# A change to a kernel

A Trainium2 kernel in raw Bass. Each change is traced through the code before it is run; then its result is given, and at the end why.

## The inputs

The reference program's inputs, by name, type and shape:

~~~text
x: float32 [4, 256, 128]
ctx_1024: float32 [4, 256, 128]
L0_attn_Wq: float32 [128, 128]
L0_attn_Wk: float32 [128, 128]
L0_attn_Wv: float32 [128, 128]
L0_attn_Wo: float32 [128, 128]
L0_xattn_W_kv: float32 [128, 256]
L0_xattn_W_q: float32 [128, 128]
L0_xattn_W_proj: float32 [128, 128]
L0_xattn_b_proj: float32 [128]
L0_ffn_gate_w: float32 [128, 8]
L0_ffn_w1: float32 [8, 128, 512]
L0_ffn_b1: float32 [8, 512]
L0_ffn_w2: float32 [8, 512, 128]
L0_ffn_b2: float32 [8, 128]
~~~

## The kernel

This version passes the check below. Parts that the changes do not touch are left out, as marked.

~~~python
from contextlib import ExitStack
import concourse.bass as bass
from concourse import mybir
ALU = mybir.AluOpType
ACT = mybir.ActivationFunctionType
AX_X = mybir.AxisListType.X
F32 = mybir.dt.float32
BF16 = mybir.dt.bfloat16
U32 = mybir.dt.uint32
NB, S, D = 4, 256, 128
P = 128
NT = S // P
NH, HD = 16, 8
NG, GH = 4, 4
NE, TOPK, FF = 8, 2, 512
NC = FF // P
NPART = 3
ROWS = 96
MAXROW = 96
VW = 32
SCALE = float(HD) ** -0.5
EPS = 1e-5
NHID = 4
UP_EARLY = 8
MASKED = -2.0 ** 100
FFN_STEPS = ((-11, "u0"), (-10, "u1"), (-9, "u2"), (-8, "u3"), (-4, "u4"), (-3, "u5"), (-2, "u6"), (-1, "u7"),
# ... lines 27 to 29 left out
LAG = 11
NJOB = 2 * NB
GRP_UNITS = (3, 4)
def plan():
    extra = {}
    def put(half, *step):
        extra.setdefault(half, []).append(step)
    start = [("ln_stats", 0, 0), ("ln_apply", 0, 0), ("ln_turn", 0, 0), ("ln_stats", 0, 1),
             ("ln_stats", 0, 2), ("ln_stats", 0, 3), ("ln_apply", 0, 1), ("init_stack", 0, 0), ("qk_self", 0, 0),
             ("ln_turn", 0, 1), ("constants", 0, 0), ("stack_write", 0, 0), ("stack_read", 0, 0),
             ("ln_apply", 0, 2), ("ln_apply", 0, 3), ("qk_self", 0, 1),
             ("ln_turn", 0, 2), ("ln_turn", 0, 3), ("ctx_turn", 1, 0), ("ctx_turn", 1, 1), ("ctx_turn", 1, 2),
             ("ctx_turn", 1, 3), ("init_v", 0, 0),
             ("init_stack", 0, 1), ("stack_write", 0, 1), ("stack_read", 0, 1), ("v_self", 0, 0), ("init_v", 0, 1)]
    for b in (2, 3):
        n = 8 * b - 16
        put(n + 1, "qk_self", 0, b)
        put(n + 7, "init_stack", 0, b)
        put(n + 9, "stack_write", 0, b)
        put(n + 11, "stack_read", 0, b)
        put(n + 13, "init_v", 0, b)
    for b in range(1, NB):
        put(8 * b + 1, "v_self", 0, b)
    for j in range(NJOB):
# ... lines 54 to 61 left out
        put(m + 3, "ln_apply", s + 1, b)
        put(m + 4, "ln_turn", s + 1, b)
        if s == 0:
            put(m - 2, "k_cross", 1, b)
            put(m + 3, "stack_write_k", 1, b)
            put(m + 3, "v_cross", 1, b)
            put(m + 4, "stack_read_k", 1, b)
            put(m + 5, "q_cross", 1, b)
            put(m + 5, "stack_write", 1, b)
            put(m + 7, "stack_read", 1, b)
# ... lines 72 to 75 left out
    last = 2 * NG * NJOB + LAG
    for half, names in FFN_STEPS:
# ... lines 78 to 86 left out
    for half in range(last + 24):
        units = []
        for kind, m in (("scores_max", half), ("scores_exp", half - LAG)):
# ... lines 90 to 95 left out
        if 0 <= n < NJOB * NG:
            order.append(("values", *divmod(n // NG, NB), n % NG, h))
        order += extra.get(half, [])
    uses = {"ln_turn": 1, "qk_self": 2, "v_self": 1, "ctx_turn": 1, "k_cross": 1, "v_cross": 1, "q_cross": 1,
            "max_rows": 1, "o_turn": 2, "o_back": 1, "o_proj": 1, "route": 1}
    count, total, steps = [0, 0], 0, []
    a_unit = b_unit = 0
    norms = {}
    for kind, s, b, *g in order:
        misc = []
        for _ in range(uses.get(kind, 0)):
            bank = total % 2
            count[bank] += 1
            misc.append((bank, count[bank]))
# ... lines 110 to 121 left out
def a_units_until(job):
    return sum(NG * GRP_UNITS[j // NB] for j in range(job + 1))
def b_units_until(group):
    return sum(GRP_UNITS[n // (NG * NB)] for n in range(group + 1))
def build(nc, x, ctx_in, w_self, w_cross, b_proj, rope, gate_w, w1_biases, w2, out):
    steps, a_total, b_total = plan()
    use = {(st["kind"], st["s"], st["b"]): st["misc"] for st in steps if st["misc"]}
    scratch = nc.dram_tensor("scratch", [2, NB, 2, NPART, P, S], BF16).ap()
    with ExitStack() as ctx:
        def sb(name, shape, dt=F32):
            return ctx.enter_context(nc.sbuf_tensor(name, shape, dt))
        def sem(name):
            return ctx.enter_context(nc.semaphore(name))
        def sems(name, n=NB):
            return [sem(f"{name}{i}") for i in range(n)]
        res = sb("res", [P, NB, NT, D])
        ctx_tok = sb("ctx_tok", [P, NB, NT, D])
        wS = sb("wS", [P, 6, D])
        wC = sb("wC", [P, 4, D])
        gate_sb = sb("gate_sb", [P, NE])
        rope_sb = sb("rope_sb", [P, 2, S])
# ... lines 143 to 147 left out
        ones = sb("ones", [P, P])
# ... lines 149 to 154 left out
        xnT = sb("xnT", [P, NB, S])
        ctxT = sb("ctxT", [P, NB, S])
        rot = sb("rot", [P, 2, 2, 2, S])
        kc = sb("kc", [P, 2, S])
        hid = sb("hid", [P, NHID, NC, S])
        parts = hid[:, 0:3].rearrange("p n c t -> p (n c t)").bitcast(BF16).rearrange(
            "p (b w i t) -> p b w i t", b=NB, w=2, i=NPART)
        stackQ = sb("stackQ", [MAXROW + 2, NB, NH, S], BF16)
        stackK = sb("stackK", [MAXROW + 2, NB, NH, S], BF16)
        V = sb("V", [P, NB, NT, NH, VW])
        negmax = sb("negmax", [P, NB, NH, NT])
        maxT = sb("maxT", [NT * NH, NB, 2, P], BF16)
        E = sb("E", [P, 3, GH, NT, S])
# ... lines 168 to 175 left out
        NW = 6
        w1s = sb("w1s", [P, NW, FF + NC])
        w2s = sb("w2s", [P, NW, NC, D])
        psA = ctx.enter_context(nc.psum_tensor("psA", [P, 2, 512], F32))
        psB = ctx.enter_context(nc.psum_tensor("psB", [P, 2, 512], F32))
        psV = ctx.enter_context(nc.psum_tensor("psV", [P, 2, 512], F32))
        psM = ctx.enter_context(nc.psum_tensor("psM", [P, 2, 512], F32))
        def up_bank(q):
            if q < UP_EARLY:
                return psA[:, q % 2]
            return (psA[:, 0], psA[:, 1], psB[:, 0], psB[:, 1])[(q - UP_EARLY) % 4]
        def sum_bank(b):
            return psV[:, b % 2]
        x_in, ctx_loaded = sems("x_in"), sem("ctx_loaded")
        wS_in, wC_in, rope_in = sem("wS_in"), sem("wC_in"), sem("rope_in")
        gate_in, bproj_in = sem("gate_in"), sem("bproj_in")
        ident_set, consts, stack_init, v_init = sem("ident_set"), sem("consts"), sems("stack_init"), sem("v_init")
        misc_full, misc_taken = sems("misc_full", 2), sems("misc_taken", 2)
        var_ready, rstd_ready, xn_ready = sem("var_ready"), sem("rstd_ready"), sem("xn_ready")
        parts_self, parts_k, parts_q = sems("parts_self"), sems("parts_k"), sems("parts_q")
        scr_q, scr_k, part_written = sems("scr_q"), sems("scr_k"), sems("part_written", NB * NPART)
        q_in, k_in, maxrow_in = sems("q_in"), sems("k_in"), sems("maxrow_in")
        a_full, a_taken = sem("a_full"), sem("a_taken")
        b_full, b_taken = sem("b_full"), sem("b_taken")
        v_full, v_taken = sem("v_full"), sem("v_taken")
# ... lines 201 to 211 left out
        def _(sp):
            for b in range(NB):
                sp.dma_start(res[:, b], x[b].rearrange("(t p) d -> p t d", p=P)).then_inc(x_in[b], 16)
                if b == 0:
                    sp.dma_start(wS[:, :, :], w_self).then_inc(wS_in, 16)
                    sp.dma_start(rope_sb[:, :, :], rope).then_inc(rope_in, 16)
            sp.dma_start(ctx_tok[:, :, :, :],
                         ctx_in.rearrange("b (t p) d -> p (b t) d", p=P)).then_inc(ctx_loaded, 16)
            sp.dma_start(wC[:, :, :], w_cross).then_inc(wC_in, 16)
            sp.dma_start(gate_sb[:, :], gate_w).then_inc(gate_in, 16)
            sp.dma_start(bproj[:, :], b_proj.partition_broadcast(P)).then_inc(bproj_in, 16)
            def write_parts(s, b, which, done):
                sp.dma_start(scratch[s, b, which].rearrange("i p t -> p i t"), parts[:, b, which]).then_inc(done, 16)
            def write_both(b, i):
                sp.dma_start(scratch[0, b, :, i].rearrange("w p t -> p w t"), parts[:, b, :, i]).then_inc(
                    part_written[b * NPART + i], 16)
            def read_q(s, b, i):
                r = i * NPART * HD
                src = scratch[s, b, 0, i]
                thrice = bass.AP(src.tensor, src.offset, [[0, NPART], [NH * S, HD], [1, NH * S]])
                sp.dma_start(stackQ[r:r + NPART * HD, b], thrice).then_inc(q_in[b], 16)
            def read_k(s, b):
                for i in range(NPART):
                    r = i * NPART * HD
                    sp.dma_start(stackK[r:r + NPART * HD, b],
                                 scratch[s, b, 1].rearrange("i (d h) t -> (i d) h t", h=NH)).then_inc(k_in[b], 16)
            for st in steps:
                kind, s, b = st["kind"], st["s"], st["b"]
                if kind == "stack_write" and s == 0:
                    for i in range(NPART):
                        sp.wait_ge(parts_self[b], i + 1)
                        write_both(b, i)
                if kind == "stack_read" and s == 0:
                    sp.wait_ge(stack_init[b], 2)
                    for i in range(NPART - 1):
                        sp.wait_ge(part_written[b * NPART + i], 16)
                        read_q(s, b, i)
                    sp.wait_ge(part_written[b * NPART + NPART - 1], 16)
                    read_k(s, b)
                    read_q(s, b, NPART - 1)
                if kind == "stack_write_k":
                    sp.wait_ge(parts_k[b], NPART)
                    write_parts(s, b, 1, scr_k[b])
                if kind == "stack_read_k":
                    sp.wait_ge(b_full, b_units_until(NG * (b + 1) - 1))
                    sp.wait_ge(scr_k[b], 16)
                    read_k(s, b)
                if kind == "stack_write" and s == 1:
                    sp.wait_ge(parts_q[b], 1)
                    write_parts(s, b, 0, scr_q[b])
                if kind == "stack_read" and s == 1:
                    sp.wait_ge(scr_q[b], 16)
                    for i in range(NPART):
                        read_q(s, b, i)
                if kind == "max_rows":
                    sp.wait_ge(misc_taken[st["misc"][0][0]], st["misc"][0][1])
                    for i in range(2):
                        sp.dma_start(stackQ[MAXROW + i:MAXROW + i + 1, b].rearrange("o h (t q) -> o (h t) q", t=NT),
# ... lines 270 to 288 left out
        def _(pool):
            own = [0]
            def then(ins):
                own[0] += 1
                ins.then_inc(pool_own, 1)
                pool.wait_ge(pool_own, own[0])
            def split(src, dst, ready):
                pool.tensor_copy(dst[:, :, 0], src).then_inc(ready, 1)
                pool.wait_ge(ready, 1)
                then(pool.tensor_tensor(src, src, dst[:, :, 0], ALU.subtract))
                pool.tensor_copy(dst[:, :, 1], src).then_inc(ready, 1)
                pool.wait_ge(ready, 2)
                pool.tensor_tensor(dst[:, :, 2], src, dst[:, :, 1], ALU.subtract).then_inc(ready, 1)
            def constants():
                pool.memset(euler[:, :], 2.718281828459045).then_inc(consts, 1)
                then(pool.memset(ident16[:, :], 0.0))
                pool.affine_select(out=ident16[:, :], in_=ident16[:, :], compare_op=ALU.not_equal, fill=1.0, base=0,
                                   pattern=[[-1, P]], channel_multiplier=1).then_inc(consts, 1)
                for m, sign in ((mask16, 1), (mask16T, -1)):
                    then(pool.memset(m[:, :, :], 0.0))
                    pool.affine_select(out=m[:, :, :], in_=m[:, :, :], compare_op=ALU.is_ge, fill=MASKED, base=0,
                                       pattern=[[0, GH], [-sign, P]], channel_multiplier=sign).then_inc(consts, 1)
            pool.memset(ones[:, :], 1.0).then_inc(consts, 1)
            then(pool.memset(neg_half[:, :], -0.5))
            then(pool.memset(ident[:, :], 0.0))
            pool.affine_select(out=ident[:, :], in_=ident[:, :], compare_op=ALU.not_equal, fill=1.0, base=0,
                               pattern=[[-1, P]], channel_multiplier=1).then_inc(ident_set, 1)
            def init_v(b):
                then(pool.memset(V[:, b], 0.0))
                pool.memset(V[:, b, :, :, HD:HD + 1], 1.0).then_inc(v_init, 1)
                pool.wait_ge(v_init, b + 1)
            def init_stack(b):
                pool.memset(stackQ[0:ROWS, b].bitcast(F32), 0.0).then_inc(stack_init[b], 1)
                pool.memset(stackK[:, b].bitcast(F32), ONES16).then_inc(stack_init[b], 1)
            def rsqrt_var(n, b):
                pool.wait_ge(var_ready, n + 1)
                then(pool.tensor_scalar(rstd[:, b, :], mv[:, b, :, 1], EPS, None, ALU.add))
                pool.tensor_tensor(rstd[:, b, :], rstd[:, b, :], neg_half[:, :], ALU.pow).then_inc(rstd_ready, 1)
                pool.wait_ge(rstd_ready, n + 1)
            for st in steps:
                kind, s, b, g, misc = st["kind"], st["s"], st["b"], st["g"], st["misc"]
                if kind == "ln_stats":
                    rsqrt_var(st["norm"], b)
                if kind == "constants":
                    constants()
                if kind == "init_v":
                    init_v(b)
                if kind == "init_stack":
                    init_stack(b)
                if kind == "qk_self" and b >= 2:
                    for bank, k in misc:
                        pool.wait_ge(misc_taken[bank], k)
                    cs, sn = rot[:, b % 2, 0], rot[:, b % 2, 1]
                    then(pool.tensor_tensor(cs, cs, sn, ALU.add))
                    split(cs, parts[:, b], parts_self[b])
                if kind == "q_cross":
                    if b == 0:
                        pool.wait_ge(bproj_in, 16)
                    pool.wait_ge(xn_ready, NB + b + 1)
                    pool.tensor_tensor(res[:, b], res[:, b],
                                       bproj[:, :].rearrange("p (o d) -> p o d", o=1).to_broadcast([P, NT, D]),
                                       ALU.add).then_inc(bias_added, 1)
                if kind == "k_cross":
                    bank, k = misc[0]
                    pool.wait_ge(misc_taken[bank], k)
                    kk = kc[:, b % 2:b % 2 + 1]
                    split(kk, parts[:, b, 1:2], parts_k[b])
                if kind == "route":
                    bank, k = misc[0]
                    pool.wait_ge(misc_taken[bank], k)
                    pool.tensor_tensor(small[:, b, 1], euler[:, :], small[:, b, 0], ALU.pow).then_inc(probs_ready, 1)
                if kind == "moe_up" and s == 0 and g == 0:
# ... lines 361 to 366 left out
        def _(dve):
            own = [0]
            def then(ins):
                own[0] += 1
                ins.then_inc(dve_own, 1)
                dve.wait_ge(dve_own, own[0])
            def split(src, dst, ready):
                dve.tensor_copy(dst[:, :, 0], src).then_inc(ready, 1)
                dve.wait_ge(ready, 1)
                then(dve.tensor_tensor(src, src, dst[:, :, 0], ALU.subtract))
                dve.tensor_copy(dst[:, :, 1], src).then_inc(ready, 1)
                dve.wait_ge(ready, 2)
                dve.tensor_tensor(dst[:, :, 2], src, dst[:, :, 1], ALU.subtract).then_inc(ready, 1)
            for st in steps:
                kind, s, b, g, misc, unit = st["kind"], st["s"], st["b"], st["g"], st["misc"], st["unit"]
                job = s * NB + b
# ... lines 383 to 398 left out
                if kind == "qk_self":
                    if b == 0:
                        dve.wait_ge(rope_in, 16)
                    for i, (bank, k) in enumerate(misc):
                        dve.wait_ge(misc_full[bank], k)
                        table = rope_sb[:, i:i + 1, :].to_broadcast([P, 2, S])
                        dve.tensor_tensor(rot[:, b % 2, i], psM[:, bank].rearrange("p (a t) -> p a t", a=2), table,
                                          ALU.mult).then_inc(misc_taken[bank], 1)
                    if b < 2:
                        for bank, k in misc:
                            dve.wait_ge(misc_taken[bank], k)
                        cs = rot[:, b % 2, 0]
                        then(dve.tensor_tensor(cs, cs, rot[:, b % 2, 1], ALU.add))
                        split(cs, parts[:, b], parts_self[b])
                if kind == "q_cross":
                    bank, k = misc[0]
                    dve.wait_ge(misc_full[bank], k)
                    qq, dst = rot[:, b % 2, 0, 0], parts[:, b, 0]
                    then(dve.tensor_copy(dst[:, 0], psM[:, bank, 0:S]))
# ... lines 418 to 483 left out
                if kind == "moe_up" and 2 * (b * TOPK + s) + g < UP_EARLY:
                    n = b * TOPK + s
                    q = 2 * n + g
                    if q == 0:
                        for i in range(NB):
                            dve.wait_ge(scr_q[i], 16)
                            dve.wait_ge(scr_k[i], 16)
                    dve.wait_ge(up_full, q + 1)
                    dve.tensor_copy(hid[:, n % NHID, 2 * g:2 * g + 2, :],
                                    up_bank(q).rearrange("p (c t) -> p c t", c=2)).then_inc(up_taken, 1)
# ... lines 494 to 498 left out
        def _(act):
            for st in steps:
# ... lines 501 to 514 left out
                if kind in ("v_self", "v_cross"):
                    bank, k = misc[0]
                    act.wait_ge(misc_full[bank], k)
                    if kind == "v_self":
                        act.wait_ge(v_init, b + 1)
                    else:
                        act.wait_ge(v_full, NG * (b + 1))
                    act.activation(V[:, b, :, :, 0:HD],
                                   psM[:, bank, 0:S].rearrange("p (t h d) -> p t h d", t=NT, h=NH),
                                   ACT.Copy).then_inc(misc_taken[bank], 1)
                if kind == "k_cross":
                    bank, k = misc[0]
# ... lines 527 to 572 left out
        def _(pe):
            def misc_free(bank, k):
                if k > 1:
                    pe.wait_ge(misc_taken[bank], k - 1)
            def taken(kind, s, b):
                for bank, k in use[(kind, s, b)]:
                    pe.wait_ge(misc_taken[bank], k)
            def turn(src, bank):
                for t in range(NT):
                    last = pe.transpose(psM[:, bank, t * P:(t + 1) * P], src[:, t, :], ident[:, :])
                return last
            for st in steps:
# ... lines 585 to 589 left out
                if kind == "ln_turn":
                    if s == 0 and b == 0:
                        pe.wait_ge(ident_set, 1)
                    pe.wait_ge(xn_ready, st["norm"] + 1)
                    turn(xn[:, b], bank).then_inc(misc_full[bank], 1)
                if kind == "qk_self":
                    if b == 0:
                        pe.wait_ge(wS_in, 16)
                    taken("ln_turn", 0, b)
                    for i, (bank, k) in enumerate(misc):
                        misc_free(bank, k)
                        for a in range(2):
                            last = pe.matmul(psM[:, bank, a * S:(a + 1) * S], wS[:, 2 * i + a, :], xnT[:, b, :],
                                             start=True, stop=True)
                        last.then_inc(misc_full[bank], 1)
                if kind == "v_self":
                    for t in range(NT):
                        last = pe.matmul(psM[:, bank, t * P:(t + 1) * P], xnT[:, b, t * P:(t + 1) * P], wS[:, 4, :],
                                         start=True, stop=True)
                    last.then_inc(misc_full[bank], 1)
                if kind == "ctx_turn":
                    if b == 0:
# ... lines 612 to 628 left out
                if kind == "scores_max":
                    u, bank = st["u"], unit % 2
                    if unit == 0:
                        pe.wait_ge(consts, 5)
                    if g == 0 and u == 0:
                        pe.wait_ge(q_in[b], 16 * NPART * (s + 1))
                        pe.wait_ge(k_in[b], 16 * NPART * (s + 1))
                    if unit >= 2:
                        pe.wait_ge(a_taken, unit - 1)
                    if s == 0 and u == 0:
                        heads, t, keys = range(g * GH, (g + 1) * GH), 0, P
# ... lines 640 to 655 left out
                if kind == "scores_exp":
# ... lines 657 to 665 left out
                    else:
                        heads, t, q0 = range(g * GH + 2 * (u % 2), g * GH + 2 * (u % 2) + 2), u // 2, 0
                    n = S - q0
                    for i, h in enumerate(heads):
                        last = pe.matmul(psB[:, bank, i * n:(i + 1) * n], stackK[:, b, h, t * P:(t + 1) * P],
                                         stackQ[:, b, h, q0:S], start=(s == 1 or i == 0), stop=(s == 1),
                                         skip_group_check=True)
# ... lines 673 to 677 left out
                if kind == "values":
                    grp, t = job * NG + g, st["u"]
                    if t == 0:
                        if grp >= 2:
                            pe.wait_ge(v_taken, grp - 1)
                        if g == 0:
                            taken("v_self" if s == 0 else "v_cross", s, b)
                        pe.wait_ge(b_taken, b_units_until(grp))
                    q0 = P if s == 0 and t == 1 else 0
                    for i in range(GH):
                        last = pe.matmul(psV[i * VW:(i + 1) * VW, grp % 2, q0:S], V[:, b, t, g * GH + i, :],
                                         E[:, grp % 3, i, t, q0:S], start=(t == 0), stop=(t == 1),
                                         skip_group_check=True, tile_position=(0, i * VW))
                    if t == 1:
# ... lines 692 to 700 left out
                if kind == "o_back":
                    taken("o_turn", s, b)
                    turn(oN[:, job % 2], bank).then_inc(misc_full[bank], 1)
                if kind == "o_proj":
                    taken("o_back", s, b)
                    w = wS[:, 5, :] if s == 0 else wC[:, 3, :]
                    for t in range(NT):
                        last = pe.matmul(psM[:, bank, t * P:(t + 1) * P], oNT[:, job % 2, t * P:(t + 1) * P], w,
                                         start=True, stop=True)
# ... lines 710 to 755 left out
                                             w2s[:, n % NW, c, :], start=False,
                                             stop=(s == TOPK - 1 and c == NC - 1), skip_group_check=True)
                    last.then_inc(down_done, 1)
ONES16 = 1.0 + 0x3F80 * 2.0 ** -23
def kernel(x, ctx_1024, L0_attn_Wq, L0_attn_Wk, L0_attn_Wv, L0_attn_Wo, L0_xattn_W_kv, L0_xattn_W_q,
           L0_xattn_W_proj, L0_xattn_b_proj, L0_ffn_gate_w, L0_ffn_w1, L0_ffn_b1, L0_ffn_w2, L0_ffn_b2):
    import numpy as np
    import concourse.bacc as bacc
    from concourse.bass_utils import run_bass_kernel_spmd as run
    by_dim = np.arange(NH * HD).reshape(NH, HD).T.reshape(-1)
    turned = np.roll(np.arange(NH * HD).reshape(NH, HD), HD // 2, axis=1).T.reshape(-1)
    wq, wk = np.asarray(L0_attn_Wq), np.asarray(L0_attn_Wk)
    w_self = np.stack([wq[by_dim].T, wk[by_dim].T, wq[turned].T, wk[turned].T,
                       np.asarray(L0_attn_Wv).T, np.asarray(L0_attn_Wo).T], axis=1)
    kv = np.asarray(L0_xattn_W_kv)
    w_cross = np.stack([np.asarray(L0_xattn_W_q)[:, by_dim], kv[:, :D][:, by_dim], kv[:, D:],
                        np.asarray(L0_xattn_W_proj)], axis=1)
    freq = np.float32(1.0) / np.float32(10000.0) ** (np.arange(0, HD, 2, dtype=np.float32) / np.float32(HD))
    angle = np.outer(np.arange(S, dtype=np.float32), freq.astype(np.float32)).astype(np.float32)
    angle = np.concatenate([angle, angle], axis=1).T
    sign = np.where(np.arange(HD) < HD // 2, -1.0, 1.0).astype(np.float32)[:, None]
    rope = np.stack([np.repeat(np.cos(angle), NH, axis=0), np.repeat(np.sin(angle) * sign, NH, axis=0)], axis=1)
    b1_chunks = np.asarray(L0_ffn_b1).reshape(NE, NC, P).transpose(0, 2, 1)
    w1_biases = np.concatenate([np.asarray(L0_ffn_w1), b1_chunks], axis=2)
    w2_bias = np.concatenate([np.asarray(L0_ffn_w2), np.asarray(L0_ffn_b2)[:, None]], axis=1)
    arrays = {
        "x_dram": x, "ctx_dram": ctx_1024, "w_self_dram": w_self, "w_cross_dram": w_cross,
        "b_proj_dram": np.asarray(L0_xattn_b_proj), "rope_dram": rope.astype(np.float32), "gate_dram": L0_ffn_gate_w,
        "w1_dram": w1_biases, "w2_dram": w2_bias,
    }
    arrays = {k: np.ascontiguousarray(v) for k, v in arrays.items()}
    nc = bacc.Bacc("TRN2", target_bir_lowering=False, num_devices=1)
    args = [nc.dram_tensor(k, v.shape, mybir.dt.from_np(v.dtype), kind="ExternalInput").ap() for k, v in arrays.items()]
    out = nc.dram_tensor("out_dram", (NB, S, D), F32, kind="ExternalOutput").ap()
    build(nc, *args, out)
    r = run(nc, [arrays], core_ids=[0])
    return r.results[0]["out_dram"]
~~~

## The check

Each version is built for the chip and then run in the instruction-level simulator with its race detector on. The run must end, and the outputs must be finite and agree with the reference within bounds. A version can fail by a data race, a semaphore race, a deadlock, NaN or inf, wrong values, a read of memory that it has not written, or a refusal by the build. The simulator fills memory that was never written with NaN and refuses most reads of bytes that still belong to an earlier tile. The race detector takes semaphore waits and drains, with what follows from them, as order. Queue order serves between TensorE's matmuls and transposes, except in the row-tile case below; on another engine it does not order a compute instruction's write after an earlier compute instruction's read, whatever the distance. It also counts as data races, when nothing orders them, two engines on one PSUM bank and 32-partition quadrant, reads included; two matmuls from different row tiles of one tiling mode into one bank and quadrant; and two Pool instructions in which different Q7 cores both read or both write the same 16 partitions, the cores being counted from each operand's start partition. A wait on an engine's compute instruction covers its earlier compute instructions. Most reads of SBUF or PSUM bytes last written under another tensor's name are refused, padding included.

## Change 1, to the kernel above

~~~diff
--- before.py
+++ after.py
@@ -15,9 +15,10 @@
 NE, TOPK, FF = 8, 2, 512
 NC = FF // P
 NPART = 3
-ROWS = 96
-MAXROW = 96
+ROWS = NPART * NPART * HD
+MAXROW = ROWS
 VW = 32
+VC = HD + 1
 SCALE = float(HD) ** -0.5
 EPS = 1e-5
 NHID = 4
@@ -34,20 +35,19 @@
     extra = {}
     def put(half, *step):
         extra.setdefault(half, []).append(step)
-    start = [("ln_stats", 0, 0), ("ln_apply", 0, 0), ("ln_turn", 0, 0), ("ln_stats", 0, 1),
-             ("ln_stats", 0, 2), ("ln_stats", 0, 3), ("ln_apply", 0, 1), ("init_stack", 0, 0), ("qk_self", 0, 0),
-             ("ln_turn", 0, 1), ("constants", 0, 0), ("stack_write", 0, 0), ("stack_read", 0, 0),
-             ("ln_apply", 0, 2), ("ln_apply", 0, 3), ("qk_self", 0, 1),
-             ("ln_turn", 0, 2), ("ln_turn", 0, 3), ("ctx_turn", 1, 0), ("ctx_turn", 1, 1), ("ctx_turn", 1, 2),
-             ("ctx_turn", 1, 3), ("init_v", 0, 0),
-             ("init_stack", 0, 1), ("stack_write", 0, 1), ("stack_read", 0, 1), ("v_self", 0, 0), ("init_v", 0, 1)]
+    start = [("ln_stats", 0, 0), ("ln_apply", 0, 0), ("ln_turn", 0, 0), ("ln_stats", 0, 1), ("qk_self", 0, 0),
+             ("constants", 0, 0), ("ln_apply", 0, 1), ("stack_write", 0, 0), ("stack_read", 0, 0), ("ln_turn", 0, 1),
+             ("ctx_turn", 1, 0), ("ctx_turn", 1, 1), ("k_cross", 1, 0), ("ctx_turn", 1, 2), ("k_cross", 1, 1),
+             ("ctx_turn", 1, 3), ("qk_self", 0, 1), ("v_self", 0, 0), ("k_cross", 1, 2), ("v_cross", 1, 0),
+             ("k_cross", 1, 3), ("ln_stats", 0, 2), ("ln_apply", 0, 2), ("v_cross", 1, 1), ("ln_stats", 0, 3),
+             ("ln_apply", 0, 3), ("stack_write", 0, 1), ("stack_read", 0, 1), ("ln_turn", 0, 2), ("v_cross", 1, 2),
+             ("ln_turn", 0, 3), ("v_cross", 1, 3), ("stack_write_k", 1, 0), ("stack_write_k", 1, 1),
+             ("stack_write_k", 1, 2), ("stack_write_k", 1, 3)]
     for b in (2, 3):
         n = 8 * b - 16
         put(n + 1, "qk_self", 0, b)
-        put(n + 7, "init_stack", 0, b)
         put(n + 9, "stack_write", 0, b)
-        put(n + 11, "stack_read", 0, b)
-        put(n + 13, "init_v", 0, b)
+        put(n + 10, "stack_read", 0, b)
     for b in range(1, NB):
         put(8 * b + 1, "v_self", 0, b)
     for j in range(NJOB):
@@ -62,10 +62,7 @@
         put(m + 3, "ln_apply", s + 1, b)
         put(m + 4, "ln_turn", s + 1, b)
         if s == 0:
-            put(m - 2, "k_cross", 1, b)
-            put(m + 3, "stack_write_k", 1, b)
-            put(m + 3, "v_cross", 1, b)
-            put(m + 4, "stack_read_k", 1, b)
+            put(m, "stack_read_k", 1, b)
             put(m + 5, "q_cross", 1, b)
             put(m + 5, "stack_write", 1, b)
             put(m + 7, "stack_read", 1, b)
@@ -96,14 +93,15 @@
         if 0 <= n < NJOB * NG:
             order.append(("values", *divmod(n // NG, NB), n % NG, h))
         order += extra.get(half, [])
-    uses = {"ln_turn": 1, "qk_self": 2, "v_self": 1, "ctx_turn": 1, "k_cross": 1, "v_cross": 1, "q_cross": 1,
+    uses = {"ln_turn": 1, "qk_self": 1, "v_self": 1, "ctx_turn": 1, "k_cross": 1, "v_cross": 1, "q_cross": 1,
             "max_rows": 1, "o_turn": 2, "o_back": 1, "o_proj": 1, "route": 1}
     count, total, steps = [0, 0], 0, []
     a_unit = b_unit = 0
     norms = {}
     for kind, s, b, *g in order:
         misc = []
-        for _ in range(uses.get(kind, 0)):
+        first_qk = kind == "qk_self" and b == 0
+        for _ in range(0 if first_qk else uses.get(kind, 0)):
             bank = total % 2
             count[bank] += 1
             misc.append((bank, count[bank]))
@@ -136,7 +134,8 @@
             return [sem(f"{name}{i}") for i in range(n)]
         res = sb("res", [P, NB, NT, D])
         ctx_tok = sb("ctx_tok", [P, NB, NT, D])
-        wS = sb("wS", [P, 6, D])
+        wQK = sb("wQK", [P, 2, D])
+        wVO = sb("wVO", [P, 2, D])
         wC = sb("wC", [P, 4, D])
         gate_sb = sb("gate_sb", [P, NE])
         rope_sb = sb("rope_sb", [P, 2, S])
@@ -159,9 +158,11 @@
         hid = sb("hid", [P, NHID, NC, S])
         parts = hid[:, 0:3].rearrange("p n c t -> p (n c t)").bitcast(BF16).rearrange(
             "p (b w i t) -> p b w i t", b=NB, w=2, i=NPART)
+        parts_ctx = sb("parts_ctx", [P, NB, NPART, S], BF16)
         stackQ = sb("stackQ", [MAXROW + 2, NB, NH, S], BF16)
         stackK = sb("stackK", [MAXROW + 2, NB, NH, S], BF16)
-        V = sb("V", [P, NB, NT, NH, VW])
+        ones16 = sb("ones16", [P, S], BF16)
+        V = sb("V", [P, 2, NB, NT, NH, VC])
         negmax = sb("negmax", [P, NB, NH, NT])
         maxT = sb("maxT", [NT * NH, NB, 2, P], BF16)
         E = sb("E", [P, 3, GH, NT, S])
@@ -187,13 +188,16 @@
         def sum_bank(b):
             return psV[:, b % 2]
         x_in, ctx_loaded = sems("x_in"), sem("ctx_loaded")
-        wS_in, wC_in, rope_in = sem("wS_in"), sem("wC_in"), sem("rope_in")
+        wQK_in, wVO_in, wC_in, rope_in = sem("wQK_in"), sem("wVO_in"), sem("wC_in"), sem("rope_in")
         gate_in, bproj_in = sem("gate_in"), sem("bproj_in")
-        ident_set, consts, stack_init, v_init = sem("ident_set"), sem("consts"), sems("stack_init"), sem("v_init")
+        ident_set, consts, v_init, v_zeroed = sem("ident_set"), sem("consts"), sem("v_init"), sem("v_zeroed")
+        ones16_set, ones_in = sem("ones16_set"), sem("ones_in")
         misc_full, misc_taken = sems("misc_full", 2), sems("misc_taken", 2)
         var_ready, rstd_ready, xn_ready = sem("var_ready"), sem("rstd_ready"), sem("xn_ready")
-        parts_self, parts_k, parts_q = sems("parts_self"), sems("parts_k"), sems("parts_q")
-        scr_q, scr_k, part_written = sems("scr_q"), sems("scr_k"), sems("part_written", NB * NPART)
+        parts_k_self, parts_q_self = sems("parts_k_self"), sems("parts_q_self")
+        scr_k_self, scr_q_self = sems("scr_k_self"), sems("scr_q_self")
+        parts_k, parts_q, scr_q, scr_k = sems("parts_k"), sems("parts_q"), sems("scr_q"), sems("scr_k")
+        rope_first, qk_full = sem("rope_first"), sem("qk_full")
         q_in, k_in, maxrow_in = sems("q_in"), sems("k_in"), sems("maxrow_in")
         a_full, a_taken = sem("a_full"), sem("a_taken")
         b_full, b_taken = sem("b_full"), sem("b_taken")
@@ -213,56 +217,56 @@
             for b in range(NB):
                 sp.dma_start(res[:, b], x[b].rearrange("(t p) d -> p t d", p=P)).then_inc(x_in[b], 16)
                 if b == 0:
-                    sp.dma_start(wS[:, :, :], w_self).then_inc(wS_in, 16)
+                    sp.dma_start(wQK[:, :, :], w_self[:, 0:2, :]).then_inc(wQK_in, 16)
                     sp.dma_start(rope_sb[:, :, :], rope).then_inc(rope_in, 16)
             sp.dma_start(ctx_tok[:, :, :, :],
                          ctx_in.rearrange("b (t p) d -> p (b t) d", p=P)).then_inc(ctx_loaded, 16)
+            sp.dma_start(wVO[:, :, :], w_self[:, 4:6, :]).then_inc(wVO_in, 16)
             sp.dma_start(wC[:, :, :], w_cross).then_inc(wC_in, 16)
             sp.dma_start(gate_sb[:, :], gate_w).then_inc(gate_in, 16)
             sp.dma_start(bproj[:, :], b_proj.partition_broadcast(P)).then_inc(bproj_in, 16)
-            def write_parts(s, b, which, done):
-                sp.dma_start(scratch[s, b, which].rearrange("i p t -> p i t"), parts[:, b, which]).then_inc(done, 16)
-            def write_both(b, i):
-                sp.dma_start(scratch[0, b, :, i].rearrange("w p t -> p w t"), parts[:, b, :, i]).then_inc(
-                    part_written[b * NPART + i], 16)
-            def read_q(s, b, i):
-                r = i * NPART * HD
-                src = scratch[s, b, 0, i]
-                thrice = bass.AP(src.tensor, src.offset, [[0, NPART], [NH * S, HD], [1, NH * S]])
-                sp.dma_start(stackQ[r:r + NPART * HD, b], thrice).then_inc(q_in[b], 16)
+            def write_parts(s, b, which, src, done):
+                sp.dma_start(scratch[s, b, which].rearrange("i p t -> p i t"), src).then_inc(done, 16)
+            def read_q(s, b):
+                src = scratch[s, b, 0]
+                thrice = bass.AP(src.tensor, src.offset, [[NH * S, NPART * HD], [0, NPART], [1, NH * S]])
+                sp.dma_start(stackQ[0:ROWS, b], thrice).then_inc(q_in[b], 16)
             def read_k(s, b):
+                src = scratch[s, b, 1]
+                by_part = bass.AP(src.tensor, src.offset, [[NH * S, HD], [P * S, NPART], [1, NH * S]])
                 for i in range(NPART):
                     r = i * NPART * HD
-                    sp.dma_start(stackK[r:r + NPART * HD, b],
-                                 scratch[s, b, 1].rearrange("i (d h) t -> (i d) h t", h=NH)).then_inc(k_in[b], 16)
+                    sp.dma_start(stackK[r:r + NPART * HD, b], by_part).then_inc(k_in[b], 16)
+            sp.wait_ge(ones16_set, 1)
+            for i in range(2):
+                half = ones16[i * P // 2:(i + 1) * P // 2, :]
+                sp.dma_start(stackK[MAXROW + i:MAXROW + i + 1].rearrange("o b h t -> o (b h) t"),
+                             half).then_inc(ones_in, 16)
             for st in steps:
                 kind, s, b = st["kind"], st["s"], st["b"]
                 if kind == "stack_write" and s == 0:
-                    for i in range(NPART):
-                        sp.wait_ge(parts_self[b], i + 1)
-                        write_both(b, i)
+                    sp.wait_ge(parts_k_self[b], NPART)
+                    write_parts(0, b, 1, parts[:, b, 1], scr_k_self[b])
+                    sp.wait_ge(parts_q_self[b], NPART)
+                    write_parts(0, b, 0, parts[:, b, 0], scr_q_self[b])
                 if kind == "stack_read" and s == 0:
-                    sp.wait_ge(stack_init[b], 2)
-                    for i in range(NPART - 1):
-                        sp.wait_ge(part_written[b * NPART + i], 16)
-                        read_q(s, b, i)
-                    sp.wait_ge(part_written[b * NPART + NPART - 1], 16)
+                    sp.wait_ge(scr_k_self[b], 16)
                     read_k(s, b)
-                    read_q(s, b, NPART - 1)
+                    sp.wait_ge(scr_q_self[b], 16)
+                    read_q(s, b)
                 if kind == "stack_write_k":
                     sp.wait_ge(parts_k[b], NPART)
-                    write_parts(s, b, 1, scr_k[b])
+                    write_parts(s, b, 1, parts_ctx[:, b], scr_k[b])
                 if kind == "stack_read_k":
                     sp.wait_ge(b_full, b_units_until(NG * (b + 1) - 1))
                     sp.wait_ge(scr_k[b], 16)
                     read_k(s, b)
                 if kind == "stack_write" and s == 1:
                     sp.wait_ge(parts_q[b], 1)
-                    write_parts(s, b, 0, scr_q[b])
+                    write_parts(s, b, 0, parts[:, b, 0], scr_q[b])
                 if kind == "stack_read" and s == 1:
                     sp.wait_ge(scr_q[b], 16)
-                    for i in range(NPART):
-                        read_q(s, b, i)
+                    read_q(s, b)
                 if kind == "max_rows":
                     sp.wait_ge(misc_taken[st["misc"][0][0]], st["misc"][0][1])
                     for i in range(2):
@@ -293,12 +297,12 @@
                 ins.then_inc(pool_own, 1)
                 pool.wait_ge(pool_own, own[0])
             def split(src, dst, ready):
-                pool.tensor_copy(dst[:, :, 0], src).then_inc(ready, 1)
+                pool.tensor_copy(dst[:, 0], src).then_inc(ready, 1)
                 pool.wait_ge(ready, 1)
-                then(pool.tensor_tensor(src, src, dst[:, :, 0], ALU.subtract))
-                pool.tensor_copy(dst[:, :, 1], src).then_inc(ready, 1)
+                then(pool.tensor_tensor(src, src, dst[:, 0], ALU.subtract))
+                pool.tensor_copy(dst[:, 1], src).then_inc(ready, 1)
                 pool.wait_ge(ready, 2)
-                pool.tensor_tensor(dst[:, :, 2], src, dst[:, :, 1], ALU.subtract).then_inc(ready, 1)
+                pool.tensor_tensor(dst[:, 2], src, dst[:, 1], ALU.subtract).then_inc(ready, 1)
             def constants():
                 pool.memset(euler[:, :], 2.718281828459045).then_inc(consts, 1)
                 then(pool.memset(ident16[:, :], 0.0))
@@ -308,18 +312,13 @@
                     then(pool.memset(m[:, :, :], 0.0))
                     pool.affine_select(out=m[:, :, :], in_=m[:, :, :], compare_op=ALU.is_ge, fill=MASKED, base=0,
                                        pattern=[[0, GH], [-sign, P]], channel_multiplier=sign).then_inc(consts, 1)
-            pool.memset(ones[:, :], 1.0).then_inc(consts, 1)
             then(pool.memset(neg_half[:, :], -0.5))
             then(pool.memset(ident[:, :], 0.0))
             pool.affine_select(out=ident[:, :], in_=ident[:, :], compare_op=ALU.not_equal, fill=1.0, base=0,
                                pattern=[[-1, P]], channel_multiplier=1).then_inc(ident_set, 1)
-            def init_v(b):
-                then(pool.memset(V[:, b], 0.0))
-                pool.memset(V[:, b, :, :, HD:HD + 1], 1.0).then_inc(v_init, 1)
-                pool.wait_ge(v_init, b + 1)
-            def init_stack(b):
-                pool.memset(stackQ[0:ROWS, b].bitcast(F32), 0.0).then_inc(stack_init[b], 1)
-                pool.memset(stackK[:, b].bitcast(F32), ONES16).then_inc(stack_init[b], 1)
+            pool.memset(ones16[:, :], 1.0).then_inc(ones16_set, 1)
+            pool.memset(V[:, :, :, :, :, HD:VC].rearrange("p w b t h o -> p (w b t) (h o)"), 1.0).then_inc(v_init, 1)
+            pool.memset(ones[:, :], 1.0).then_inc(consts, 1)
             def rsqrt_var(n, b):
                 pool.wait_ge(var_ready, n + 1)
                 then(pool.tensor_scalar(rstd[:, b, :], mv[:, b, :, 1], EPS, None, ALU.add))
@@ -331,16 +330,13 @@
                     rsqrt_var(st["norm"], b)
                 if kind == "constants":
                     constants()
-                if kind == "init_v":
-                    init_v(b)
-                if kind == "init_stack":
-                    init_stack(b)
-                if kind == "qk_self" and b >= 2:
+                if kind == "qk_self" and b >= 1:
                     for bank, k in misc:
                         pool.wait_ge(misc_taken[bank], k)
-                    cs, sn = rot[:, b % 2, 0], rot[:, b % 2, 1]
-                    then(pool.tensor_tensor(cs, cs, sn, ALU.add))
-                    split(cs, parts[:, b], parts_self[b])
+                    for w, ready in ((1, parts_k_self[b]), (0, parts_q_self[b])):
+                        cs, sn = rot[:, b % 2, 0, w], rot[:, b % 2, 1, w]
+                        then(pool.tensor_tensor(cs, cs, sn, ALU.add))
+                        split(cs, parts[:, b, w], ready)
                 if kind == "q_cross":
                     if b == 0:
                         pool.wait_ge(bproj_in, 16)
@@ -351,8 +347,7 @@
                 if kind == "k_cross":
                     bank, k = misc[0]
                     pool.wait_ge(misc_taken[bank], k)
-                    kk = kc[:, b % 2:b % 2 + 1]
-                    split(kk, parts[:, b, 1:2], parts_k[b])
+                    split(kc[:, b % 2], parts_ctx[:, b], parts_k[b])
                 if kind == "route":
                     bank, k = misc[0]
                     pool.wait_ge(misc_taken[bank], k)
@@ -371,12 +366,21 @@
                 ins.then_inc(dve_own, 1)
                 dve.wait_ge(dve_own, own[0])
             def split(src, dst, ready):
-                dve.tensor_copy(dst[:, :, 0], src).then_inc(ready, 1)
+                dve.tensor_copy(dst[:, 0], src).then_inc(ready, 1)
                 dve.wait_ge(ready, 1)
-                then(dve.tensor_tensor(src, src, dst[:, :, 0], ALU.subtract))
-                dve.tensor_copy(dst[:, :, 1], src).then_inc(ready, 1)
+                then(dve.tensor_tensor(src, src, dst[:, 0], ALU.subtract))
+                dve.tensor_copy(dst[:, 1], src).then_inc(ready, 1)
                 dve.wait_ge(ready, 2)
-                dve.tensor_tensor(dst[:, :, 2], src, dst[:, :, 1], ALU.subtract).then_inc(ready, 1)
+                dve.tensor_tensor(dst[:, 2], src, dst[:, 1], ALU.subtract).then_inc(ready, 1)
+            def rope_terms(bank, out, sem_done):
+                h = P // 2
+                raw = bank.rearrange("p (w t) -> p w t", w=2)
+                cos = rope_sb[:, 0:1, :].to_broadcast([P, 2, S])
+                dve.tensor_tensor(out[:, 0], raw, cos, ALU.mult)
+                dve.tensor_tensor(out[0:h, 1], raw[h:P], rope_sb[0:h, 1:2, :].to_broadcast([h, 2, S]), ALU.mult)
+                dve.tensor_tensor(out[h:P, 1], raw[0:h], rope_sb[h:P, 1:2, :].to_broadcast([h, 2, S]),
+                                  ALU.mult).then_inc(sem_done, 1)
+            dve.memset(psV[:, :, :], 0.0).then_inc(v_zeroed, 1)
             for st in steps:
                 kind, s, b, g, misc, unit = st["kind"], st["s"], st["b"], st["g"], st["misc"], st["unit"]
                 job = s * NB + b
@@ -399,17 +403,19 @@
                 if kind == "qk_self":
                     if b == 0:
                         dve.wait_ge(rope_in, 16)
-                    for i, (bank, k) in enumerate(misc):
+                        dve.wait_ge(qk_full, 1)
+                        rope_terms(psB[:, 0], rot[:, 0], rope_first)
+                        dve.wait_ge(rope_first, 1)
+                        for w, ready in ((1, parts_k_self[b]), (0, parts_q_self[b])):
+                            cs = rot[:, 0, 0, w]
+                            then(dve.tensor_tensor(cs, cs, rot[:, 0, 1, w], ALU.add))
+                            split(cs, parts[:, b, w], ready)
+                    else:
+                        bank, k = misc[0]
                         dve.wait_ge(misc_full[bank], k)
-                        table = rope_sb[:, i:i + 1, :].to_broadcast([P, 2, S])
-                        dve.tensor_tensor(rot[:, b % 2, i], psM[:, bank].rearrange("p (a t) -> p a t", a=2), table,
-                                          ALU.mult).then_inc(misc_taken[bank], 1)
-                    if b < 2:
-                        for bank, k in misc:
-                            dve.wait_ge(misc_taken[bank], k)
-                        cs = rot[:, b % 2, 0]
-                        then(dve.tensor_tensor(cs, cs, rot[:, b % 2, 1], ALU.add))
-                        split(cs, parts[:, b], parts_self[b])
+                        if b >= 2:
+                            dve.wait_ge(parts_q_self[b - 2], NPART)
+                        rope_terms(psM[:, bank], rot[:, b % 2], misc_taken[bank])
                 if kind == "q_cross":
                     bank, k = misc[0]
                     dve.wait_ge(misc_full[bank], k)
@@ -487,7 +493,6 @@
                     if q == 0:
                         for i in range(NB):
                             dve.wait_ge(scr_q[i], 16)
-                            dve.wait_ge(scr_k[i], 16)
                     dve.wait_ge(up_full, q + 1)
                     dve.tensor_copy(hid[:, n % NHID, 2 * g:2 * g + 2, :],
                                     up_bank(q).rearrange("p (c t) -> p c t", c=2)).then_inc(up_taken, 1)
@@ -515,11 +520,7 @@
                 if kind in ("v_self", "v_cross"):
                     bank, k = misc[0]
                     act.wait_ge(misc_full[bank], k)
-                    if kind == "v_self":
-                        act.wait_ge(v_init, b + 1)
-                    else:
-                        act.wait_ge(v_full, NG * (b + 1))
-                    act.activation(V[:, b, :, :, 0:HD],
+                    act.activation(V[:, s, b, :, :, 0:HD],
                                    psM[:, bank, 0:S].rearrange("p (t h d) -> p t h d", t=NT, h=NH),
                                    ACT.Copy).then_inc(misc_taken[bank], 1)
                 if kind == "k_cross":
@@ -594,17 +595,17 @@
                     turn(xn[:, b], bank).then_inc(misc_full[bank], 1)
                 if kind == "qk_self":
                     if b == 0:
-                        pe.wait_ge(wS_in, 16)
+                        pe.wait_ge(wQK_in, 16)
                     taken("ln_turn", 0, b)
-                    for i, (bank, k) in enumerate(misc):
-                        misc_free(bank, k)
-                        for a in range(2):
-                            last = pe.matmul(psM[:, bank, a * S:(a + 1) * S], wS[:, 2 * i + a, :], xnT[:, b, :],
-                                             start=True, stop=True)
-                        last.then_inc(misc_full[bank], 1)
+                    dst, full = (psB[:, 0], qk_full) if b == 0 else (psM[:, bank], misc_full[bank])
+                    for w in range(2):
+                        last = pe.matmul(dst[:, w * S:(w + 1) * S], wQK[:, w, :], xnT[:, b, :], start=True, stop=True)
+                    last.then_inc(full, 1)
                 if kind == "v_self":
+                    if b == 0:
+                        pe.wait_ge(wVO_in, 16)
                     for t in range(NT):
-                        last = pe.matmul(psM[:, bank, t * P:(t + 1) * P], xnT[:, b, t * P:(t + 1) * P], wS[:, 4, :],
+                        last = pe.matmul(psM[:, bank, t * P:(t + 1) * P], xnT[:, b, t * P:(t + 1) * P], wVO[:, 0, :],
                                          start=True, stop=True)
                     last.then_inc(misc_full[bank], 1)
                 if kind == "ctx_turn":
@@ -631,7 +632,7 @@
                     if unit == 0:
                         pe.wait_ge(consts, 5)
                     if g == 0 and u == 0:
-                        pe.wait_ge(q_in[b], 16 * NPART * (s + 1))
+                        pe.wait_ge(q_in[b], 16 * (s + 1))
                         pe.wait_ge(k_in[b], 16 * NPART * (s + 1))
                     if unit >= 2:
                         pe.wait_ge(a_taken, unit - 1)
@@ -666,6 +667,8 @@
                     else:
                         heads, t, q0 = range(g * GH + 2 * (u % 2), g * GH + 2 * (u % 2) + 2), u // 2, 0
                     n = S - q0
+                    if unit == 0:
+                        pe.wait_ge(ones_in, 32)
                     for i, h in enumerate(heads):
                         last = pe.matmul(psB[:, bank, i * n:(i + 1) * n], stackK[:, b, h, t * P:(t + 1) * P],
                                          stackQ[:, b, h, q0:S], start=(s == 1 or i == 0), stop=(s == 1),
@@ -682,10 +685,13 @@
                             pe.wait_ge(v_taken, grp - 1)
                         if g == 0:
                             taken("v_self" if s == 0 else "v_cross", s, b)
+                        if grp == 0:
+                            pe.wait_ge(v_init, 1)
+                            pe.wait_ge(v_zeroed, 1)
                         pe.wait_ge(b_taken, b_units_until(grp))
                     q0 = P if s == 0 and t == 1 else 0
                     for i in range(GH):
-                        last = pe.matmul(psV[i * VW:(i + 1) * VW, grp % 2, q0:S], V[:, b, t, g * GH + i, :],
+                        last = pe.matmul(psV[i * VW:i * VW + VC, grp % 2, q0:S], V[:, s, b, t, g * GH + i, :],
                                          E[:, grp % 3, i, t, q0:S], start=(t == 0), stop=(t == 1),
                                          skip_group_check=True, tile_position=(0, i * VW))
                     if t == 1:
@@ -703,7 +709,7 @@
                     turn(oN[:, job % 2], bank).then_inc(misc_full[bank], 1)
                 if kind == "o_proj":
                     taken("o_back", s, b)
-                    w = wS[:, 5, :] if s == 0 else wC[:, 3, :]
+                    w = wVO[:, 1, :] if s == 0 else wC[:, 3, :]
                     for t in range(NT):
                         last = pe.matmul(psM[:, bank, t * P:(t + 1) * P], oNT[:, job % 2, t * P:(t + 1) * P], w,
                                          start=True, stop=True)
@@ -756,7 +762,6 @@
                                              w2s[:, n % NW, c, :], start=False,
                                              stop=(s == TOPK - 1 and c == NC - 1), skip_group_check=True)
                     last.then_inc(down_done, 1)
-ONES16 = 1.0 + 0x3F80 * 2.0 ** -23
 def kernel(x, ctx_1024, L0_attn_Wq, L0_attn_Wk, L0_attn_Wv, L0_attn_Wo, L0_xattn_W_kv, L0_xattn_W_q,
            L0_xattn_W_proj, L0_xattn_b_proj, L0_ffn_gate_w, L0_ffn_w1, L0_ffn_b1, L0_ffn_w2, L0_ffn_b2):
     import numpy as np
~~~

### Trace

1. Hunks in order.
 - Constants: `ROWS`/`MAXROW` 96→72; `VC`=9.
 - `plan`: the prologue is reordered, cross K/V move into it, the init steps go, `stack_read_k` moves m+4→m, and `qk_self` takes one misc bank (none for b=0).
 - Tensors: `wS`→`wQK`,`wVO`; new `parts_ctx`, `ones16`; `V` gains a pass dim and 9 columns. Semaphores are renamed or added.
 - SP: loads split, one `read_q`, reordered `read_k`, ones rows by DMA.
 - Pool: 2-D `split`, init memsets moved, q/k roped separately from b=1.
 - DVE: `rope_terms`, `psV` memset, fewer waits.
 - ACT: `V[:, s, b]`, waits gone.
 - PE: first qk goes to `psB[:, 0]`, new waits, 9-row values output.

2. Space per partition. `V` goes from 4·2·16·32·4 = 16384 to 2·4·2·16·9·4 = 9216. `parts_ctx` adds 6144 and `ones16` 512. Weights drop from 3072 to 2048. The net is −1536 bytes, so nothing grows.

3. Do the stack rows still pair? In `scratch[s,b,w]`, stepping d costs NH*S = 4096 elements and a part costs P*S = 32768 = 8·4096. `read_q` therefore walks 24 rows (i,d), each three times: row 24i+3d+r holds Q part i, dim d. `read_k` in block i walks d outer and part inner: row 24i+3d+p holds K part p, dim d. Row 0 is (Q0,d0)·(K0,d0); row 26 is (Q1,d0)·(K2,d0); row 71 is (Q2,d7)·(K2,d7). All nine products per dim appear once. Destination counts are 72·4096 and 24·4096, as in the sources.

4. Who writes rows 72 and 73 of `stackK`, now that `init_stack` is gone? The SP waits `ones16_set`, then sends 64×256 ones into `stackK[MAXROW + i:...]`, viewed as 1×(4·16)×256. Both DMAs add to `ones_in`, and PE waits `ones_in` 32 at exp unit 0. That is the full sum of both, so no partial count passes. `stackQ` rows 72 and 73 come from `max_rows` at `MAXROW + i`. No compute engine starts at partition 72. The operand slices of `scores_max` are in left-out lines.

5. Counts: `q_in` gets 16 per pass, waited as `16 * (s + 1)`; `k_in` gets 48, waited as 48 and 96. The second-pass K read waits `b_full` for the batch's last exp group, and the second Q read stands behind it on SP, so the old rows are no longer being read. The formula for m is left out. At m the SP wait could hold back only later steps such as a later job's `max_rows`, which the awaited exp units of this job do not need.

6. Rope by partition swap. `turned` rolls dims by 4, so row d*16+h takes (d+4)%8: a shift of 64 partitions. `out[0:h, 1]` takes `raw[h:P]` times `rope_sb[0:h]`, and the other half mirrors it, with the sign in the table. Is the operand pair legal? One input is PSUM and one SBUF; the Trainium skill's refusal for differing start partitions concerns SBUF inputs, and it allows one PSUM tensor input. Only the third write increments, and its wait covers the two before it.

7. `psB[:, 0]` for b=0: PE writes, `qk_full` rises, DVE reads, `rope_first` is waited, then splits feed `parts_k_self` → SP → `k_in` → PE before any scores. Exp unit 0 uses bank 0 after that chain. No bank conflict.

8. `rot` reuse: b=2 rewrites `rot[:, 0]` after `parts_q_self[0]` = 3 (DVE's own); b=3 rewrites `rot[:, 1]` after `parts_q_self[1]` = 3 (Pool). That last increment is the final instruction of the Q split, after the K split on the same engine. For b=1 the slot is fresh. `q_cross` on `rot` follows the second norm of its batch, whose `rstd_ready` comes from Pool after those splits.

9. `parts_ctx` takes the cross K, so `parts` holds self Q/K and cross Q only. FFN drops `scr_k` but keeps `scr_q`. Could the self K DMA still read `parts[:, b, 1]` when `hid` is written? `scr_k_self` is waited by SP before `read_k`, whose `k_in` PE needed long before. Closed.

10. `kc[:, b % 2]` now gets batches 0..3 in the prologue. Does `k_cross` 2 wait for Pool's split of batch 0? The ACT write lies in left-out lines. The bank release `misc_taken` precedes Pool's split and cannot give that order. In the earlier version the same two-slot reuse needed an order too, perhaps an explicit wait on `parts_k`, perhaps one through norms. This stays open and is not grounds for a failure.

11. Values. The stationary tile is 128×9 and the output `psV[i * VW:i * VW + VC, ...]`: quadrant i, rows 0–8, start 32i, matching `tile_position`. Denominator row 8 is unchanged. Rows 9–31 are no longer written by matmul. Would a reader of full quadrants meet NaN? `dve.memset(psV[:, :, :], 0.0)` covers both banks, fp32; `start` clears bits and not data per the Trainium skill, so the zeros remain. PE waits `v_zeroed` at group 0, covering bank 1 for group 1. Nothing accumulates into rows 9–31 until the FFN sums, whose opening lines are left out.

12. `V` column 8: one Pool memset covers both passes, and PE waits `v_init` 1. ACT writes columns 0:8 only, disjoint bytes. The removed `v_full` wait guarded overwriting pass-0 V; `V[:, s, b]` now separates the passes. `wVO_in` is waited at `v_self` 0, before later `o_proj`.

13. `consts`: ones, euler, ident16 and two masks make 5, ones still first. `ones16` goes with its own semaphore.

14. Deadlock by hand. Pool runs stats 0, stats 1, constants, k_cross 0, 1, qk 1, k_cross 2, 3, stats 2. DVE runs stats 1, qk 0, apply 1, ... qk 1, stats 2. Each waits on an earlier step of the one global order. Misc banks alternate and qk 0 takes none. SP's `stack_write_k` stands after writes and reads of batches 0 and 1, all fed by earlier steps. `bank` for qk b≥1 comes from left-out lines 585–589, which already supply it (and presumably the free wait) to `ln_turn` and `v_self`.

15. Weighing: no printed line gives a certain fault. The riskiest new access is the 9-row values output read with its padding, closed by the `psV` memset and `pe.wait_ge(v_zeroed, 1)`. The remaining doubt is the compressed reuse of `kc`, where a data race would be the form of failure. The forecast is a pass.

Verdict before the run: it passes the check (chance of passing: 72 in 100).

### Result

The version passed the check. It also gave the right result on a Trainium2 chip.

## Why change 1 passed

A near version deadlocked:

~~~text
DeadlockException: Deadlock detected!
simulate(): machine quiescent with 32 timeline(s) still parked — deadlock:
  core 0 I-1262: parked on SemWait { wait: SyncWait { sync_type: semaphore, id: 117, ant_name: Some("misc_full1"), wait_mode: sem_ge_imm, wait_value: Some(11), wait_reg: None }, receive_overhead_ns: 8 }
  core 0 I-1776: parked on SemWait { wait: SyncWait { sync_type: semaphore, id: 157, ant_name: Some("q_in0"), wait_mode: sem_ge_imm, wait_value: Some(48), wait_reg: None }, receive_overhead_ns: 12 }
[cut]
~~~

From that version to this one (the hunks that bear on the fault; 6 others are left out):

~~~diff
--- before.py
+++ after.py
@@ -629,5 +633,5 @@
                         pe.wait_ge(consts, 5)
                     if g == 0 and u == 0:
-                        pe.wait_ge(q_in[b], 16 * NPART * (s + 1))
+                        pe.wait_ge(q_in[b], 16 * (s + 1))
                         pe.wait_ge(k_in[b], 16 * NPART * (s + 1))
                     if unit >= 2:
~~~

The change most easily breaks at the count on `q_in`. The old `read_q(s, b, i)` ran three times a pass, each adding 16, so the scores waited for `16 * NPART * (s + 1)`. The new `read_q` is one DMA a pass: `q_in[b]` reaches 16 after the first and 32 after the second. `pe.wait_ge(q_in[b], 16 * (s + 1))` asks for exactly those totals. `read_k` still sends three DMAs, so `k_in` rightly keeps `16 * NPART * (s + 1)`.

The near version kept the factor on `q_in`. Its message names `q_in0` with `wait_value: Some(48)`, which is 16 * 3 * 1, the first-pass wait of batch 0. Only 16 can have arrived, and the second pass's read lies behind first-pass work. The printed line with that value is on PE, so I-1776 is likely the wait before the first scores. The parked `misc_full1` wait for 11 is likely a consumer of a bank that the stopped PE never fills; the message does not name its engine.

The deciding rule comes from the code: a wait must not exceed the increments that can precede it. The Trainium skill adds that a DMA's data has landed only at its full 16. The version's pass on the chip is given; the near version on a chip is not run.

The trace in hindsight. Step 5 decided it: `q_in` gets 16 per pass and `k_in` 48, matching waits of 16 and 32 on one, 48 and 96 on the other. Step 3's rows, step 4's 32 on `ones_in` and step 2's −1536 bytes recount correctly.

Step 5's `max_rows` ordering, step 8's `q_cross` claim, step 10's `kc` reuse and step 14's bank-free wait rested on left-out lines or guesses. The pass shows that none raised a race or deadlock in the checked run; it does not print the lines that order `kc`.

To carry over. When several DMAs on one semaphore are merged into one, recount the increments per pass and rescale every wait on that semaphore, leaving alone a sister semaphore whose DMA count did not change.
